# A change to a kernel

A Trainium2 kernel in Tile for eight cores. Each change is traced through the code before it is run; then its result is given, and at the end why.

## The inputs

From the reference program:

~~~python
kernel_name = 'mk_seq_preln_d1_jaxref_r4_7b0c52'
~~~

The reference program's inputs, by name, type and shape, before any split over the cores:

~~~text
L0_attn_x: bfloat16 [2, 2048, 256]
L0_attn_Wq: bfloat16 [256, 256]
L0_attn_Wk: bfloat16 [256, 256]
L0_attn_Wv: bfloat16 [256, 256]
L0_attn_Wb: bfloat16 [256, 4]
L0_attn_conv_q: bfloat16 [256, 1, 4]
L0_attn_conv_k: bfloat16 [256, 1, 4]
L0_attn_conv_v: bfloat16 [256, 1, 4]
L0_attn_g: bfloat16 [64]
L0_attn_Wo: bfloat16 [256, 256]
L0_ffn_centroids: bfloat16 [8, 256]
L0_ffn_routing_bias: bfloat16 [8]
L0_ffn_Wfc_r: bfloat16 [8, 1024, 256]
L0_ffn_Wproj_r: bfloat16 [8, 256, 1024]
L0_ffn_Wfc_sh: bfloat16 [2, 1024, 256]
L0_ffn_Wproj_sh: bfloat16 [2, 256, 1024]
~~~

## The kernel

This version passes the check below. Parts that the changes do not touch are left out, as marked.

~~~python
import numpy as np
import ml_dtypes
import concourse.bass as bass
from concourse import mybir
from concourse.libnrt import PhysicalAddress
from concourse.replica_groups import get_dma_mask_from_physical, logical_to_physical_core_id
AF = mybir.ActivationFunctionType
ALU = mybir.AluOpType
AX = mybir.AxisListType
BF = mybir.dt.bfloat16
F32 = mybir.dt.float32
GROUPS = [list(range(8))]
def input_shard_spec():
    c8 = ("core_a", "core_b", "hbm")
    return {
        "L0_ffn_Wfc_r": (c8, None, None),
        "L0_ffn_Wproj_r": (c8, None, None),
        "L0_ffn_Wfc_sh": ("core_a", ("core_b", "hbm"), None),
        "L0_ffn_Wproj_sh": ("core_a", None, ("core_b", "hbm")),
    }
def _consts():
    i = np.arange(128)
    I, J = i[:, None], i[None, :]
    b64 = (I // 64) == (J // 64)
    c = {}
    c["ident"] = np.eye(128)
    c["head"] = b64.astype(float)
    c["ones"] = np.ones((128, 128))
    hi = float(np.float32(ml_dtypes.bfloat16(64e-5)))
    c["he_hi"] = b64 * hi
    c["he_lo"] = b64 * (64e-5 - hi)
    low = ((I // 64) == (J // 64)) & (J < I)
    m8 = ((I // 8) == (J // 8)) & (J < I)
    c["nl8"] = -(m8.astype(float))
    c["nu8"] = -(m8.T.astype(float))
    c["off8t"] = -((low & ((I // 16) == (J // 16)) & ((I // 8) != (J // 8))).T.astype(float))
    c["off16"] = -((low & ((I // 16) != (J // 16))).astype(float))
    c["idm2"] = -2 * np.eye(128)
    c["tri"] = (I < J).astype(float)
    c["iota1"] = np.tile(np.arange(1, 65), (128, 1))
    c["iota65"] = np.tile(np.arange(65, 129), (128, 1))
    c["io8"] = np.tile(np.arange(8), (128, 4))
    c["sel4"] = np.stack([(i == r) for r in (0, 1, 64, 65)], 1).astype(float)
    c["chunk2"] = np.stack([(i // 64 == r) for r in (0, 1)], 1).astype(float)
    off = {}
    cols = []
    pos = 0
    for k, v in c.items():
        off[k] = (pos, v.shape[1])
        cols.append(v)
        pos += v.shape[1]
    return np.concatenate(cols, 1).astype(ml_dtypes.bfloat16), off
def _percore():
    t = np.zeros((8, 128, 48), np.float32)
    for r in range(8):
        b, s = r // 4, r % 4
        for q in range(8):
            m = 1.0 if (q // 4 == b and q < r) else 0.0
            t[r, :, 16 + q] = m if q else 0.0
            t[r, :, 24 + q] = m
            t[r, :, 32 + q] = (1.0 - m) if q else 0.0
        t[r, :, 8] = 1.0 if s > 0 else 0.0
        t[r, :, 40] = 1.0
        t[r, :, 41] = 1.0 if b == 1 else 0.0
        t[r, :, 42] = -3.0
    return t.reshape(8 * 128, 48)
def kernel(tc, ins, outs):
# ... lines 68 to 71 left out
    pdram = nc.inline_tensor(_percore(), name="kpercore")
    pid = nc.sync.partition_id()
    with (
        tc.sbuf_pool(name="sb", bufs=1) as sb,
        tc.psum_pool(name="ps", bufs=8) as pp,
    ):
        _n = [0]
        TAGS = {"ksq": "s1", "Ysb": "s1", "xn": "s2", "Pk": "s2", "diag": "s3", "lr0": "s3", "qkvT": "s4", "lr1": "s4"}
        KEEP = ("x", "pc", "cst", "idt", "xf", "xfb", "xfT", "cent", "rb", "mv2", "rs2", "s_pj", "ob", "acc", "g_sh", "g_fc0", "g_fc1", "g_pj0", "g_pj1")
        at_cm = tc.sbuf_pool(name="at", bufs=1)
        at = at_cm.__enter__()
        def T(shape, dt=BF, name="t"):
            _n[0] += 1
            return (sb if name in KEEP else at).tile(shape, dt, name=f"{name}_{_n[0]}", tag=TAGS.get(name, f"{name}_{_n[0]}"))
        def P(shape, dt=F32):
            _n[0] += 1
            return pp.tile(shape, dt, name=f"ps_{_n[0]}", tag="b")
        def H(shape, dt=F32):
            _n[0] += 1
            return pp.tile(shape, dt, name=f"ph_{_n[0]}", tag="b")
        E = mybir.EngineType
# ... lines 93 to 95 left out
        nc.gpsimd.memset(wsrc[:], 0.0)
        mv = T([128, 5, 2], F32, "mv")
        nc.gpsimd.memset(mv[:], 1.0)
        eps = T([128, 1], F32, "eps")
        nc.gpsimd.memset(eps[:], 1e-5)
        z0 = T([128, 1], F32, "z0")
        nc.gpsimd.memset(z0[:], 0.0)
        x_sb = T([128, 4, 256], BF, "x")
        idt = T([128, 128], BF, "idt")
# ... lines 105 to 118 left out
        def ld_cw(i, q):
            q.dma_start(out=cw_b[:, i], in_=ins["L0_attn_conv_" + "qkv"[i]][:, :, :].rearrange("(k p) o j -> p k (o j)", p=128))
        def ld_w(i, q):
            q.dma_start(out=wqkv[:, i], in_=ins["L0_attn_W" + "qkv"[i]][:, :].rearrange("(k p) c -> p k c", p=128))
# ... lines 123 to 125 left out
        for hf in range(2):
            nc.sync.dma_start(out=x_sb[:, 2 * hf:2 * hf + 2],
                              in_=x[bass.ds(pid * 512 + 256 * hf, 256), :].rearrange("(t p) d -> p t d", p=128))
        nc.sync.dma_start(out=xh[:], in_=x[bass.ds((pid * 512 + 4093) % 4096, 3), :])
        ld_cw(2, nc.gpsimd)
        ld_cw(0, nc.gpsimd)
        ld_w(2, nc.sync)
        nc.sync.dma_start(out=pc[:], in_=pdram[:, :][bass.ds(pid * 128, 128), :])
        ld_w(0, nc.sync)
        nc.sync.dma_start(out=fs_n[:], in_=ins["L0_ffn_Wfc_sh"][0].rearrange("(t p) d -> p t d", p=128))
        nc.sync.dma_start(out=ps_n[:], in_=ins["L0_ffn_Wproj_sh"][0].rearrange("(t p) f -> p t f", p=128))
        nc.sync.dma_start(out=fr_n[:], in_=ins["L0_ffn_Wfc_r"][0].rearrange("(t p) d -> p t d", p=128))
        nc.sync.dma_start(out=cst[:, 128:], in_=cdram[:, 128:])
        nc.sync.dma_start(out=pr_n[:], in_=ins["L0_ffn_Wproj_r"][0].rearrange("(t p) f -> p t f", p=128))
        def C(k):
            o, w = coff[k]
            return cst[:, o:o + w]
        ident = idt[:]
        nc.scalar.preload_act_table_set("natural_log_exp_and_others")
        def warm(n, dep=None):
            wps = P([128, 512])
            for i in range(n):
                nc.tensor.matmul(wps[:], wsrc[:, 0:128], wsrc[:], start=True, stop=True)
        warm(16)
        def cp(eng, out, in_):
            if eng is nc.scalar:
                eng.copy(out, in_)
            else:
                eng.tensor_copy(out, in_)
        I32 = mybir.dt.int32
        def rsqrt(out, xin, n, np_=128, iters=2):
            y = T([128, n], F32, "nr_y")
            a = T([128, n], F32, "nr_a")
            t = T([128, n], F32, "nr_t")
            y, a, t = y[0:np_], a[0:np_], t[0:np_]
            V = nc.vector
            V.tensor_scalar(y.bitcast(I32), xin.bitcast(I32), 1, None, ALU.logical_shift_right)
            V.tensor_scalar(y.bitcast(I32), y.bitcast(I32), -1, 0x5F3759DF, ALU.mult, ALU.add)
            V.tensor_scalar(a, xin, -0.5, None, ALU.mult)
            for it in range(iters):
                V.tensor_tensor(t, y, y, ALU.mult)
                V.tensor_tensor(t, t, a, ALU.mult)
                V.scalar_tensor_tensor(out if it == iters - 1 else y, t, 1.5, y, ALU.add, ALU.mult)
        diag = T([128, 3, 2, 4, 128], BF, "diag")
        cw = T([128, 4], F32, "cw")
        nc.gpsimd.tensor_copy(cw[:], cw_b[:, 1, 0])
        for j in range(4):
            nc.scalar.activation(diag[:, 1, 0, j], ident, AF.Copy, scale=cw[:, j:j + 1])
        def diag_pool(i, ct):
            n = len(ct)
            nc.gpsimd.tensor_tensor(diag[:, i, ct[0]:ct[-1] + 1].rearrange("p a b c -> p (a b) c"),
                                    ident.unsqueeze(1).to_broadcast([128, 4 * n, 128]),
                                    cw_b[:, i, ct[0]:ct[-1] + 1].rearrange("p a b -> p (a b)").unsqueeze(2).to_broadcast([128, 4 * n, 128]),
                                    ALU.mult)
# ... lines 180 to 186 left out
        nc.gpsimd.dma_start(out=cent[:], in_=ins["L0_ffn_centroids"][:, :])
        nc.gpsimd.dma_start(out=rb_b[:], in_=ins["L0_ffn_routing_bias"][:].partition_broadcast(128))
        st = T([128, 5, 6], F32, "st")
        rs = T([128, 5], F32, "rs")
        xn = T([128, 4, 256], BF, "xn")
        xnh = T([3, 256], BF, "xnh")
        for t in range(4):
            nc.vector.bn_stats(st[:, t], x_sb[:, t])
            nc.vector.bn_aggr(mv[:, t], st[:, t])
        nc.vector.bn_stats(st[0:3, 4], xh[:])
        nc.vector.bn_aggr(mv[0:3, 4], st[0:3, 4])
        for sl, np_ in ((slice(0, 4), 128), (slice(4, 5), 3)):
            nc.scalar.activation(rs[0:np_, sl], mv[0:np_, sl, 1], AF.Ln, bias=eps[0:np_, 0:1])
            nc.scalar.activation(rs[0:np_, sl], rs[0:np_, sl], AF.Exp, scale=-0.5)
        tc.keep_in_program_order(nc.scalar.preload_act_table_set("silu_and_others"))
        xnT = T([128, 2, 516], BF, "xnT")
        pts = []
        for t in range(4):
            nc.vector.tensor_scalar(xn[:, t], x_sb[:, t], mv[:, t, 0:1], rs[:, t:t + 1], ALU.subtract, ALU.mult)
            pt = H([128, 2, 128], BF)
            pts.append(pt)
            for k in range(2):
                nc.tensor.transpose(pt[:, k], xn[:, t, k * 128:k * 128 + 128], ident)
        for t in range(4):
            cp(nc.vector if t < 3 else nc.scalar, xnT[:, :, 4 + 128 * t:132 + 128 * t], pts[t][:])
        nc.vector.tensor_tensor(rs[0:3, 4:5], rs[0:3, 4:5], pc[0:3, 8:9], ALU.mult)
        nc.vector.tensor_scalar(xnh[:], xh[:], mv[0:3, 4, 0:1], rs[0:3, 4:5], ALU.subtract, ALU.mult)
        s_sh = T([128, 2, 2, 256], BF, "s_sh")
        s_fc = T([128, 2, 1024], BF, "s_fc")
        s_pj = T([128, 8, 256], BF, "s_pj")
        def w_sh(eng):
            pt = P([128, 2, 256], BF)
            for k in range(2):
                for f in range(2):
                    nc.tensor.transpose(pt[:, k, f * 128:f * 128 + 128], fs_n[:, f, k * 128:k * 128 + 128], ident)
            cp(eng, s_sh[:, 0], pt[:])
            pt = P([128, 2, 256], BF)
            for f in range(2):
                for k in range(2):
                    nc.tensor.transpose(pt[:, f, k * 128:k * 128 + 128], ps_n[:, k, f * 128:f * 128 + 128], ident)
            cp(eng, s_sh[:, 1], pt[:])
        def w_fc(k, eng):
            for h in range(2):
                pt = P([128, 4, 128], BF)
                for f in range(4):
                    nc.tensor.transpose(pt[:, f], fr_n[:, 4 * h + f, k * 128:k * 128 + 128], ident)
                cp(eng, s_fc[:, k, h * 512:h * 512 + 512], pt[:].rearrange("p f c -> p (f c)"))
        def w_pj(h, eng):
            pt = P([128, 2, 256], BF)
            for f in range(2):
                for k in range(2):
                    nc.tensor.transpose(pt[:, f, k * 128:k * 128 + 128], pr_n[:, k, (2 * h + f) * 128:(2 * h + f) * 128 + 128], ident)
            cp(eng, s_pj[:, 2 * h:2 * h + 2], pt[:])
        g_sh = T([128, 8, 1024], BF, "g_sh")
        g_fc = [T([128, 8, 1024], BF, "g_fc%d" % k) for k in range(2)]
        g_pj = [T([128, 8, 1024], BF, "g_pj%d" % k) for k in range(2)]
        bc_list = [(g_sh, s_sh[:].rearrange("p a b c -> p (a b c)")),
                   (g_fc[0], s_fc[:, 0]), (g_fc[1], s_fc[:, 1]),
                   (g_pj[0], s_pj[:, 0:4].rearrange("p a b -> p (a b)")),
                   (g_pj[1], s_pj[:, 4:8].rearrange("p a b -> p (a b)"))]
        def gather(dst, src):
            with tc.collective(replica_groups=GROUPS, shared_outs=[dst[:]], sems=1) as cc:
                (recv,) = cc.sems
                inc = cc.remote_dma_broadcast_einops(dst[:], src, remote_sem=recv, repeat="R p f -> S p R f")
                cc.wait_inc(recv, 16, acquire=[dst[:]])
        qkvT = T([128, 3, 2, 516], BF, "qkvT")
        for i in (1, 2, 0):
            for ct in range(2):
# ... lines 255 to 258 left out
                if ct == 0:
                    nc.vector.tensor_copy(qkvT[:, i, ct, 4:516], pq[:])
                else:
                    nc.scalar.copy(qkvT[:, i, ct, 4:516], pq[:])
            if i == 2:
# ... lines 264 to 283 left out
        def h64(ap):
            return ap.rearrange("p t (h d) -> p (t h) d", h=4)
        def bc(ap, n):
            return ap.unsqueeze(2).to_broadcast([128, n, 64])
        def conv_tok(i, hf, dst):
            pk = P([128, 2, 256])
            for t2 in range(2):
                t = 2 * hf + t2
                for ct in range(2):
                    for j in range(4):
                        nc.tensor.matmul(pk[:, t2, ct * 128:ct * 128 + 128],
                                         qkvT[:, i, ct, t * 128 + j + 1:t * 128 + j + 129], diag[:, i, ct, j],
                                         start=(j == 0), stop=(j == 3))
            nc.scalar.activation(dst[:, 2 * hf:2 * hf + 2], pk[:], AF.Silu)
        for hf in (1, 0):
# ... lines 299 to 309 left out
        for hf in range(2):
            conv_tok(2, hf, vt)
        w_fc(0, nc.scalar)
        for ct in range(2):
# ... lines 314 to 333 left out
        def H2():
            return H([128, 2, 128])
        def sq(name):
            return [T([128, 2, 128], BF, name + str(s)) for s in range(2)]
        L8, L8T, G, o8T, o16 = sq("L8"), sq("L8T"), sq("G"), sq("o8T"), sq("o16")
        AA = []
# ... lines 340 to 369 left out
        def mm(out, terms):
            for t in range(2):
                for n, (l, r) in enumerate(terms):
                    lt = l[:, t] if len(l.shape) == 3 else l
                    rt = r[:, t] if len(r.shape) == 3 else r
                    nc.tensor.matmul(out[:, t], lt, rt, start=(n == 0), stop=(n == len(terms) - 1))
        def stage(d1, t1, d2=None, t2=None):
            for s in range(2):
                p1 = H2()
                mm(p1, t1(s))
                if d2 is None:
                    if s == 0:
                        nc.scalar.copy(d1[s][:], p1[:])
                    else:
                        nc.vector.tensor_copy(d1[s][:], p1[:])
                else:
                    nc.scalar.copy(d1[s][:], p1[:])
                    p2 = H2()
# ... lines 388 to 394 left out
        Y, Q4T = sq("Y"), sq("Q4T")
        stage(Q4T, lambda s: [(P2[s][:], P2T[s][:]), (ident, ident)], Y, lambda s: [(P2T[s][:], G[s][:]), (ident, G[s][:])])
        X, XT = sq("X8"), sq("X8T")
        stage(X, lambda s: [(Q4T[s][:], Y[s][:])], XT, lambda s: [(Y[s][:], Q4T[s][:])])
# ... lines 399 to 402 left out
        wo = T([128, 2, 256], BF, "wo")
        nc.vector.tensor_scalar(wo[:], wo_b[:], g32[:, 0:1], None, ALU.mult)
        Pm = sq("Pm")
        stage(Pm, lambda s: [(o8T[s][:], X[s][:])])
        D, DT = sq("D"), sq("DT")
        stage(DT, lambda s: [(Pm[s][:], XT[s][:]), (ident, XT[s][:])], D, lambda s: [(XT[s][:], Pm[s][:]), (ident, X[s][:])])
        N, NT = sq("N"), sq("NT")
        stage(N, lambda s: [(DT[s][:], o16[s][:])], NT, lambda s: [(o16[s][:], DT[s][:])])
        Q2T, Y2 = sq("Q2T"), sq("Y2")
        stage(Q2T, lambda s: [(N[s][:], NT[s][:]), (ident, ident)], Y2, lambda s: [(NT[s][:], D[s][:]), (ident, D[s][:])])
        Xf = sq("Xf")
        for s in range(2):
            p1 = H2()
            mm(p1, [(Q2T[s][:], Y2[s][:])])
            (nc.scalar.mul(Xf[s][:], p1[:], 3.0) if s == 0 else nc.vector.tensor_scalar(Xf[s][:], p1[:], 3.0, None, ALU.mult))
        Ysb = T([128, 4, 256], BF, "Ysb")
        Pk = T([128, 4, 256], BF, "Pk")
        Pv = T([128, 4, 256], BF, "Pv")
        pco = H([128, 2, 2, 8])
        pys = []
        for t in range(4):
            py = H([128, 256])
            nc.tensor.matmul(py[:], Xf[t // 2][:, t % 2], kn[:, t], start=True, stop=False)
            nc.tensor.matmul(py[:], C("idm2"), kn[:, t], start=False, stop=True)
            pys.append(py)
        for t in range(4):
            nc.scalar.copy(Ysb[:, t], pys[t][:])
            pv_eng = nc.gpsimd if t < 2 else nc.vector
            nc.vector.tensor_tensor(Pk[:, t], Ysb[:, t], kb[:, t], ALU.mult)
            pv_eng.tensor_tensor(Pv[:, t], Ysb[:, t], vb[:, t], ALU.mult)
        tc.keep_in_program_order(nc.scalar.preload_act_table_set("natural_log_exp_and_others"))
        for t in range(4):
            for ab, src in ((0, Pk), (1, Pv)):
                for ct in range(2):
                    nc.tensor.matmul(pco[:, ab, ct, 2 * t:2 * t + 2], src[:, t, ct * 128:ct * 128 + 128], C("chunk2"),
                                     start=True, stop=True)
        ca = T([128, 2, 8], F32, "ca")
        cb = T([128, 2, 8], F32, "cb")
        cAB = T([128, 2, 2, 9], F32, "cAB")
        cA, cB = cAB[:, 0], cAB[:, 1]
        zer = T([128, 8], F32, "zer")
        nc.gpsimd.memset(zer[:], 0.0)
        nc.gpsimd.memset(cA[:, :, 0:1], 1.0)
        nc.gpsimd.memset(cB[:, :, 0:1], 0.0)
        nc.vector.tensor_scalar(ca[:], pco[:, 0], -1.0, 1.0, ALU.mult, ALU.add)
        nc.vector.tensor_copy(cb[:], pco[:, 1])
        for ct in range(2):
            nc.vector.tensor_tensor_scan(cA[:, ct, 1:9], ca[:, ct], zer[:], 1.0, ALU.mult, ALU.add)
        for ct in range(2):
            nc.vector.tensor_tensor_scan(cB[:, ct, 1:9], ca[:, ct], cb[:, ct], 0.0, ALU.mult, ALU.add)
        exd = T([128, 8, 4], F32, "exd")
        with tc.collective(replica_groups=GROUPS, shared_outs=[exd[:]], sems=1) as cc:
            (recv,) = cc.sems
            inc = cc.remote_dma_broadcast_einops(exd[:], cAB[:].rearrange("p a c n -> p (a c) n")[:, :, 8], remote_sem=recv,
                                                 repeat="R p f -> S p R f")
            cc.wait_inc(recv, 16, acquire=[exd[:]])
        def spec(ap):
            return ap.rearrange("p k (n c) -> p k n c", c=64)[:, :, :, 0:2]
        pqs = H([128, 2, 16])
        for ct in range(2):
            nc.tensor.matmul(pqs[:, ct].rearrange("p (n c) -> p n c", c=2), C("head"),
                             qe[:, ct].rearrange("p (n c) -> p n c", c=64)[:, :, 0:2], start=True, stop=True)
        rqf = rq[:].rearrange("p k n c -> p (k n c)")
        nc.scalar.activation(rqf, pqs[:].rearrange("p k n -> p (k n)"), AF.Ln, bias=z0[:, 0:1], scale=1.0)
        nc.scalar.activation(rqf, rqf, AF.Exp, scale=-0.5)
        pvs = H([128, 2, 16])
        for ct in range(2):
            for t in range(4):
                nc.tensor.matmul(pvs[:, ct, 4 * t:4 * t + 4], vb[:, t, ct * 128:ct * 128 + 128], C("sel4"), start=True, stop=True)
        qn = T([128, 2, 8, 2], F32, "qn")
        nc.vector.tensor_tensor(qn[:], spec(qT[:]), rq[:], ALU.mult)
        sp = T([128, 2, 8, 3], BF, "sp")
        nc.vector.tensor_tensor(sp[:, :, :, 2:3], spec(kbT[:])[:, :, :, 1:2], spec(knT[:])[:, :, :, 0:1], ALU.mult)
        nc.vector.tensor_tensor(sp[:, :, :, 0:2], qn[:], spec(knT[:]), ALU.mult)
        pal = H([128, 24])
        for ct in range(2):
            nc.tensor.matmul(pal[:], C("ones"), sp[:, ct].rearrange("p n c -> p (n c)"), start=(ct == 0), stop=(ct == 1))
        wu = T([128, 2, 2, 8, 2], F32, "wu")
        nc.vector.tensor_copy(wu[:, 0], spec(kbT[:]))
# ... lines 482 to 487 left out
        nc.vector.tensor_tensor(tmp8[:], w4[:, :, :, 0], al[:, :, 2].unsqueeze(1).to_broadcast([128, 4, 8]), ALU.mult)
        nc.vector.tensor_tensor(w4[:, :, :, 1], w4[:, :, :, 1], tmp8[:], ALU.add)
        for i in range(2):
            nc.vector.tensor_tensor(wu[:, i], wu[:, i], al[:, :, 0:2].unsqueeze(1).to_broadcast([128, 2, 8, 2]), ALU.mult)
# ... lines 492 to 502 left out
        for a in range(2):
            nc.vector.tensor_tensor(fAB[:, a], ev[:, a], pc[:, 16 + 8 * a:24 + 8 * a].unsqueeze(1).to_broadcast([128, 2, 8]), ALU.mult)
        nc.vector.tensor_tensor(fAB[:, 0], fAB[:, 0], pc[:, 32:40].unsqueeze(1).to_broadcast([128, 2, 8]), ALU.add)
        sS = T([128, 2, 8], F32, "sS")
        Sd = T([128, 2, 8], F32, "Sd")
        nc.vector.tensor_tensor_scan(sS[:].rearrange("p c r -> p (c r)"), fAB[:, 0].rearrange("p c r -> p (c r)"),
                                     fAB[:, 1].rearrange("p c r -> p (c r)"), 0.0, ALU.mult, ALU.add)
        for ct in range(2):
            nc.vector.scalar_tensor_tensor(Sd[:, ct], cA[:, ct, 0:8], sS[:, ct, 7:8], cB[:, ct, 0:8], ALU.mult, ALU.add)
        ou = [T([128, 2, 256], BF, "ou%d" % i) for i in range(2)]
        osq = [T([128, 2, 256], BF, "osq%d" % i) for i in range(2)]
        oh = [T([128, 2, 256], BF, "oh%d" % i) for i in range(2)]
        lr = [T([128, 2, 256], F32, "lr%d" % i) for i in range(2)]
        lb = [T([128, 2, 256], BF, "lb%d" % i) for i in range(2)]
        x2p = []
        st2 = T([128, 4, 6], F32, "st2")
        mv2 = T([128, 4, 2], F32, "mv2")
        ve2 = T([128, 4], F32, "ve2")
        rs2 = T([128, 4], F32, "rs2")
        for hf in range(2):
            n4 = slice(4 * hf, 4 * hf + 4)
            nc.vector.tensor_tensor(ou[hf][:].rearrange("p k (n c) -> p k n c", c=64),
                                    qT[:, :, 256 * hf:256 * hf + 256].rearrange("p k (n c) -> p k n c", c=64),
                                    Sd[:, :, n4].unsqueeze(3).to_broadcast([128, 2, 4, 64]), ALU.mult)
            so = ou[hf][:].rearrange("p k (n c) -> p k n c", c=64)[:, :, :, 0:2]
            nc.vector.tensor_tensor(so, so, adds[:, :, n4], ALU.add)
            nc.vector.tensor_tensor(osq[hf][:], ou[hf][:], ou[hf][:], ALU.mult)
        for hf in range(2):
            pss = P([128, 2, 256])
            nc.tensor.matmul(pss[:], C("he_hi"), qe[:, :, 256 * hf:256 * hf + 256], start=True, stop=False)
            nc.tensor.matmul(pss[:], C("he_lo"), qe[:, :, 256 * hf:256 * hf + 256], start=False, stop=False)
            nc.tensor.matmul(pss[:], C("head"), osq[hf][:], start=False, stop=True)
            nc.scalar.activation(lr[hf][:], pss[:], AF.Ln, bias=z0[:, 0:1], scale=1.0 / 64)
            nc.scalar.activation(lb[hf][:], lr[hf][:], AF.Exp, scale=-0.5)
            nc.vector.tensor_tensor(oh[hf][:], ou[hf][:], lb[hf][:], ALU.mult)
        for hf in range(2):
            pw = P([128, 2, 256])
            x2p.append(pw)
            for t2 in range(2):
                t = 2 * hf + t2
                nc.tensor.matmul(pw[:, t2], ident, x_sb[:, t], start=True, stop=False)
                for ct in range(2):
                    nc.tensor.matmul(pw[:, t2], oh[hf][:, ct, t2 * 128:t2 * 128 + 128], wo[:, ct], start=False, stop=(ct == 1))
            h2 = slice(2 * hf, 2 * hf + 2)
            for t in (2 * hf, 2 * hf + 1):
                nc.vector.bn_stats(st2[:, t], pw[:, t % 2])
                nc.vector.bn_aggr(mv2[:, t], st2[:, t])
            nc.scalar.activation(rs2[:, h2], mv2[:, h2, 1], AF.Ln, bias=eps[:, 0:1])
            nc.scalar.activation(rs2[:, h2], rs2[:, h2], AF.Exp, scale=-0.5)
        tc.keep_in_program_order(nc.scalar.preload_act_table_set("gelu_and_others"))
        xf = T([128, 4, 256], F32, "xf")
        xfb = T([128, 4, 256], BF, "xfb")
        xfT = T([128, 2, 512], BF, "xfT")
        pts = [H([128, 2, 128], BF) for t in range(4)]
        def xfb_t(t):
            nc.vector.tensor_scalar(xfb[:, t], x2p[t // 2][:, t % 2], mv2[:, t, 0:1], rs2[:, t:t + 1], ALU.subtract, ALU.mult)
            for k in range(2):
                nc.tensor.transpose(pts[t][:, k], xfb[:, t, k * 128:k * 128 + 128], ident)
        def xfT_t(t):
            nc.vector.tensor_copy(xfT[:, :, 128 * t:128 * t + 128], pts[t][:])
        xfb_t(0)
        xfb_t(1)
        xfT_t(0)
        xfb_t(2)
        xfT_t(1)
        xfb_t(3)
        xfT_t(2)
        xfT_t(3)
        at_cm.__exit__(None, None, None)
        wk_cm = tc.sbuf_pool(name="wk", bufs=1, reuse_waits="tile")
        wk = wk_cm.__enter__()
        def W(shape, dt=BF, name="w", tag=None):
            _n[0] += 1
            return wk.tile(shape, dt, name=f"{name}_{_n[0]}", tag=tag or f"{name}_{_n[0]}")
        def fc_w(e, k, f):
            if e < 8:
                return g_fc[k][:, e, f * 128:f * 128 + 128]
            r = (e - 8) * 4 + f // 2
            return g_sh[:, r, k * 256 + (f % 2) * 128:k * 256 + (f % 2) * 128 + 128]
        def pj_w(e, f):
            if e < 8:
                return g_pj[f // 4][:, e, (f % 4) * 256:(f % 4) * 256 + 256]
            r = (e - 8) * 4 + f // 2
            return g_sh[:, r, 512 + (f % 2) * 256:512 + (f % 2) * 256 + 256]
        io8 = C("io8").rearrange("p (t e) -> p t e", t=4)
        hs = [W([128, 8, 512], BF, "hs%d" % i) for i in range(2)]
        def fc1_sh(i):
            for f in range(8):
                p1 = P([128, 512])
                for k in range(2):
                    nc.tensor.matmul(p1[:], fc_w(8 + i, k, f), xfT[:, k], start=(k == 0), stop=(k == 1))
                nc.scalar.activation(hs[i][:, f], p1[:], AF.Gelu)
        ya = []
        def fc2_sh(i, ts):
            for t in ts:
                if i == 0 and t % 2 == 0:
                    ya.append(P([128, 2, 256]))
                for f in range(8):
                    nc.tensor.matmul(ya[t // 2][:, t % 2], hs[i][:, f, t * 128:t * 128 + 128], pj_w(8 + i, f),
                                     start=(i == 0 and t % 2 == 0 and f == 0), stop=False)
        V = nc.vector
        xfl = W([128, 4, 256], BF, "xfl")
        xlT = W([128, 2, 512], BF, "xlT")
        cT = W([128, 2, 8], BF, "cT")
        for t in range(4):
            V.tensor_scalar(xf[:, t], x2p[t // 2][:, t % 2], mv2[:, t, 0:1], rs2[:, t:t + 1], ALU.subtract, ALU.mult)
            V.tensor_tensor(xfl[:, t], xf[:, t], xfb[:, t], ALU.subtract)
        acc = T([128, 4, 256], F32, "acc")
        for hf in range(2):
            V.tensor_tensor(acc[:, 2 * hf:2 * hf + 2], x2p[hf][:], xf[:, 2 * hf:2 * hf + 2], ALU.add)
        fc1_sh(0)
        pc8 = H([128, 2, 8], BF)
        for k in range(2):
            nc.tensor.transpose(pc8[:, k], cent[:, k * 128:k * 128 + 128], ident[0:8, 0:8])
        V.tensor_copy(cT[:], pc8[:])
        for t in range(4):
            pt = H([128, 2, 128], BF)
            for k in range(2):
                nc.tensor.transpose(pt[:, k], xfl[:, t, k * 128:k * 128 + 128], ident)
            V.tensor_copy(xlT[:, :, 128 * t:128 * t + 128], pt[:])
        pr = H([128, 4, 8])
        for t in range(4):
            for n, (a, k) in enumerate(((xfT, 0), (xfT, 1), (xlT, 0), (xlT, 1))):
                nc.tensor.matmul(pr[:, t], a[:, k, t * 128:t * 128 + 128], cT[:, k], start=(n == 0), stop=(n == 3))
        raw = W([128, 4, 8], F32, "raw")
        bal = W([128, 4, 8], F32, "bal")
        mx = W([128, 4, 8], F32, "mx")
        mi = W([128, 4, 8], mybir.dt.uint32, "mi")
        V.tensor_tensor(bal[:], pr[:], rb[:].unsqueeze(1).to_broadcast([128, 4, 8]), ALU.add)
        V.tensor_copy(raw[:], pr[:])
        for t in range(4):
# ... lines 634 to 646 left out
            nc.tensor.matmul(pk[:, 4 + t], C("ones"), sel[:, t], start=True, stop=True)
        rank = W([128, 4, 8], F32, "rank")
# ... lines 649 to 655 left out
        SW = [W([128, 8, 64], BF, "SW%d" % t) for t in range(4)]
        def onehot(out, t, io):
            V.tensor_tensor(out, io.unsqueeze(1).to_broadcast([128, 8, 64]),
                            rank[:, t].unsqueeze(2).to_broadcast([128, 8, 64]), ALU.is_equal)
# ... lines 660 to 665 left out
        V.reduce_sum(sg[:].rearrange("p j t -> p (j t)"), ohr[:].rearrange("p j t e -> p (j t) e"), axis=AX.X)
        nc.scalar.activation(sg[:], sg[:], AF.Tanh, scale=0.5)
        V.tensor_tensor(w2[:, 0], sg[:, 0], sg[:, 1], ALU.subtract)
        nc.scalar.activation(w2[:, 0], w2[:, 0], AF.Tanh, scale=0.25)
        V.tensor_scalar(w2[:, 1], w2[:, 0], -0.5, 0.5, ALU.mult, ALU.add)
        V.tensor_scalar(w2[:, 0], w2[:, 0], 0.5, 0.5, ALU.mult, ALU.add)
        V.tensor_tensor(ohr[:], oh2[:], w2[:].unsqueeze(3).to_broadcast([128, 2, 4, 8]), ALU.mult)
        wt = W([128, 4, 8], F32, "wt")
        V.tensor_tensor(wt[:], ohr[:, 0], ohr[:, 1], ALU.add)
        def weigh(eng, t):
            eng.tensor_tensor(SW[t][:], S1[t][:], wt[:, t].unsqueeze(2).to_broadcast([128, 8, 64]), ALU.mult)
# ... lines 677 to 679 left out
        fc2_sh(0, range(4))
        yT = [W([128, 2, 4, 2, 64], BF, "yT%d" % i) for i in range(2)]
        for i in range(2):
            nc.gpsimd.memset(yT[i][:], 0.0)
        _, ns = nc.values_load_multi_w_load_instructions(reg[0:1, 0:8], engines=[E.PE, E.DVE, E.Activation],
                                                         min_val=1, max_val=64)
        RR = []
        for eng, st_, m in ((nc.tensor, 64, 4), (nc.scalar, 64, 8), (nc.vector, 64, 8), (nc.vector, 128, 8)):
            rs_ = [eng.shape_register(i) for i in range(8)] if len(RR) < 3 else [eng.shape_register(8 + i) for i in range(8)]
            for g in range(2):
                eng.move_shape(rs_[4 * g:4 * g + 4], [[(1, ns[4 * g + i]), (st_, m)] for i in range(4)])
            RR.append(rs_)
        RP, RA, RV, RV2 = RR
        xgs, hes, Ps, ys = {}, {}, {}, {}
        def shp(ap, R, e):
            return ap if R is None else ap.shape_from_register(R[e])
        def pr_gather(p, S, pg):
            xgs[p] = W([128, 2, 2, 4, 64], BF, "xg", tag="xg%d" % (p % 2))
            for k in range(2):
                for t in range(4):
                    nc.tensor.matmul(pg[k][:, t], xfb[:, t, k * 128:k * 128 + 128], S[t][:, 2 * p:2 * p + 2],
                                     start=True, stop=True)
                cp(nc.scalar if k == 0 else V, xgs[p][:, k].rearrange("p e t c -> p t e c"), pg[k][:])
        def ex_fc1(e, p1s, dyn=True):
            hes[e] = W([128, 8, 4, 64], BF, "he", tag="he%d" % (e % 2))
            R, A = (RP, RA) if dyn else (None, None)
            for f2 in range(4):
                p1 = p1s(f2)
                for f in range(2):
                    for k in range(2):
                        nc.tensor.matmul(shp(p1[:, f], R, e), fc_w(e, k, 2 * f2 + f),
                                         shp(xgs[e // 2][:, k, e % 2], R, e), start=(k == 0), stop=(k == 1))
                nc.scalar.activation(shp(hes[e][:, 2 * f2:2 * f2 + 2].rearrange("p f t c -> p (f t) c"), A, e),
                                     shp(p1[:].rearrange("p f t c -> p (f t) c"), A, e), AF.Gelu)
        def ex_fc2(e, p2, dyn=True):
            R = RP if dyn else None
            for k in range(2):
                for f in range(8):
                    nc.tensor.matmul(shp(p2[:, k], R, e), pj_w(e, f)[:, k * 128:k * 128 + 128],
                                     shp(hes[e][:, f], R, e), start=(f == 0), stop=(f == 7))
            V.tensor_copy(shp(yT[(e // 2) % 2][:, :, :, e % 2].rearrange("p k t c -> p (k t) c"), RV2 if dyn else None, e),
                          shp(p2[:].rearrange("p k t c -> p (k t) c"), RV if dyn else None, e))
        def pr_P(p, S, pp_):
            for t in range(4):
                nc.tensor.transpose(pp_[:, t], S[t][:, 2 * p:2 * p + 2].rearrange("p e c -> p (e c)"), ident)
            Ps[p] = W([128, 4, 128], BF, "P", tag="P%d" % (p % 2))
            V.tensor_copy(Ps[p][:], pp_[:])
        def pr_ytr(p, py):
            ys[p] = W([128, 4, 256], BF, "y", tag="y%d" % (p % 2))
            for hf in range(2):
                for t in (2 * hf, 2 * hf + 1):
                    for k in range(2):
                        nc.tensor.transpose(py[:, t, k * 128:k * 128 + 128],
                                            yT[p % 2][:, k, t].rearrange("p e c -> p (e c)"), ident)
                cp(nc.scalar if hf == 0 else V, ys[p][:, 2 * hf:2 * hf + 2], py[:, 2 * hf:2 * hf + 2])
        def pr_scatter(p, dst, first=False):
            for t in range(4):
                nc.tensor.matmul(dst[t // 2][:, t % 2], Ps[p][:, t], ys[p][:, t], start=(first and t % 2 == 0),
                                 stop=(p == 3 and t % 2 == 1))
        def PG():
            return [P([128, 4, 2, 64]) for k in range(2)]
        def P1(f2):
            return P([128, 2, 4, 64])
        fc2_sh(1, range(0, 2))
        pr_gather(0, S1, PG())
        fc2_sh(1, range(2, 4))
        for e in range(8):
            p = e // 2
            ex_fc1(e, P1)
            if e % 2 == 0:
# ... lines 750 to 753 left out
                pr_P(p, SW, P([128, 4, 128], BF))
            else:
                if p:
                    pr_ytr(p - 1, P([128, 4, 256], BF))
# ... lines 758 to 763 left out
        big = nc.values_load(reg[0:1, 8:9], engines=[E.PE, E.Activation, E.DVE, E.Pool], min_val=0, max_val=128)
        with tc.If(big > 64):
            for t in range(4):
                onehot(S1[t][:], t, C("iota65"))
# ... lines 768 to 772 left out
            for p in range(4):
                pr_gather(p, S1, [q[:].rearrange("p f t c -> p (f t c)").rearrange("p (t e c) -> p t e c", t=4, e=2) for q in pa])
                for e in (2 * p, 2 * p + 1):
                    ex_fc1(e, lambda f2: pa[f2 % 2], dyn=False)
                    ex_fc2(e, pa[0], dyn=False)
                pr_P(p, SW, pc_)
                pr_ytr(p, pb)
                pr_scatter(p, yx, first=(p == 0))
            for hf in range(2):
                V.tensor_tensor(acc[:, 2 * hf:2 * hf + 2], yx[hf][:], acc[:, 2 * hf:2 * hf + 2], ALU.add)
        ob = T([128, 4, 256], BF, "ob")
        for hf in range(2):
            V.tensor_tensor(ob[:, 2 * hf:2 * hf + 2], ya[hf][:], acc[:, 2 * hf:2 * hf + 2], ALU.add)
        ms.__exit__(None, None, None)
        of = W([128, 8, 1024], BF, "of")
        ofl = outs[0][:, :, :].flatten_outer_dims().rearrange("(r t p) d -> p r t d", r=8, p=128)
        ofv = of[:].rearrange("p r (t d) -> p r t d", t=4)
        with tc.collective(replica_groups=GROUPS, shared_outs=[of[:]], sems=2) as cc:
            for arm in tc.SwitchCoreId([E.Pool, E.SP], n=128):
                base, rank = arm.logical - arm.logical % 8, arm.logical % 8
                def phys(r):
                    return logical_to_physical_core_id(base + r, arm.node_id_4)
                dst = PhysicalAddress.from_phys(phys(0), node_id=arm.node_id_4)
                if rank:
                    cc.remote_dma(of[:, rank], ob[:].rearrange("p t d -> p (t d)"), remote_sem=cc.sems[rank // 4], pid=dst.pnc,
                                  routing_id=dst.rid, dma_engine_mask=get_dma_mask_from_physical(phys(rank), phys(0)))
                else:
                    cc.wait_entry_barrier(synchronizes=[of[:]])
                    nc.sync.dma_start(out=ofl[:, 0], in_=ob[:])
                    for g, rs_ in enumerate((range(1, 4), range(4, 8))):
                        got = sum(get_dma_mask_from_physical(phys(r), phys(0)).bit_count() for r in rs_)
                        cc.wait_inc(cc.sems[g], got, acquire=[of[:, rs_[0]:rs_[-1] + 1]])
                        nc.sync.dma_start(out=ofl[:, rs_[0]:rs_[-1] + 1], in_=ofv[:, rs_[0]:rs_[-1] + 1])
        wk_cm.__exit__(None, None, None)
~~~

## The check

Each version is built for the chip and then run in the instruction-level simulator with its race detector on. The run must end, and the outputs must be finite and agree with the reference within bounds. A version can fail by a data race, a semaphore race, a deadlock, NaN or inf, wrong values, a read of memory that it has not written, or a refusal by the build. The simulator fills memory that was never written with NaN and refuses most reads of bytes that still belong to an earlier tile. Tile gives a tile its slot at its first write; tiles of one tag take their slots in the order in which the code first writes them, while other ready work may be reordered; a deadlock over slots is found when the kernel is built. The race detector takes semaphore waits and drains, with what follows from them, as order. Queue order serves between TensorE's matmuls and transposes, except in the row-tile case below; on another engine it does not order a compute instruction's write after an earlier compute instruction's read, whatever the distance. It also counts as data races, when nothing orders them, two engines on one PSUM bank and 32-partition quadrant, reads included; two matmuls from different row tiles of one tiling mode into one bank and quadrant; and two Pool instructions in which different Q7 cores both read or both write the same 16 partitions, the cores being counted from each operand's start partition. A wait on an engine's compute instruction covers its earlier compute instructions. Most reads of SBUF or PSUM bytes last written under another tensor's name are refused, padding included.

## Change 1, to the kernel above

~~~diff
--- before.py
+++ after.py
@@ -42,6 +42,8 @@
     c["io8"] = np.tile(np.arange(8), (128, 4))
     c["sel4"] = np.stack([(i == r) for r in (0, 1, 64, 65)], 1).astype(float)
     c["chunk2"] = np.stack([(i // 64 == r) for r in (0, 1)], 1).astype(float)
+    c["nchunk2"] = -c["chunk2"]
+    c["pini"] = np.tile(np.repeat([1.0, 0.0], 16)[None, :], (128, 1))
     off = {}
     cols = []
     pos = 0
@@ -141,7 +143,7 @@
             o, w = coff[k]
             return cst[:, o:o + w]
         ident = idt[:]
-        nc.scalar.preload_act_table_set("natural_log_exp_and_others")
+        nc.scalar.preload_act_table_set("abs_reciprocal_sqrt_and_small")
         def warm(n, dep=None):
             wps = P([128, 512])
             for i in range(n):
@@ -196,8 +198,7 @@
         nc.vector.bn_stats(st[0:3, 4], xh[:])
         nc.vector.bn_aggr(mv[0:3, 4], st[0:3, 4])
         for sl, np_ in ((slice(0, 4), 128), (slice(4, 5), 3)):
-            nc.scalar.activation(rs[0:np_, sl], mv[0:np_, sl, 1], AF.Ln, bias=eps[0:np_, 0:1])
-            nc.scalar.activation(rs[0:np_, sl], rs[0:np_, sl], AF.Exp, scale=-0.5)
+            nc.scalar.activation(rs[0:np_, sl], mv[0:np_, sl, 1], AF.Abs_reciprocal_sqrt, bias=eps[0:np_, 0:1])
         tc.keep_in_program_order(nc.scalar.preload_act_table_set("silu_and_others"))
         xnT = T([128, 2, 516], BF, "xnT")
         pts = []
@@ -430,26 +431,25 @@
             pv_eng = nc.gpsimd if t < 2 else nc.vector
             nc.vector.tensor_tensor(Pk[:, t], Ysb[:, t], kb[:, t], ALU.mult)
             pv_eng.tensor_tensor(Pv[:, t], Ysb[:, t], vb[:, t], ALU.mult)
-        tc.keep_in_program_order(nc.scalar.preload_act_table_set("natural_log_exp_and_others"))
+        tc.keep_in_program_order(nc.scalar.preload_act_table_set("abs_reciprocal_sqrt_and_small"))
+        nc.tensor.matmul(pco[:].rearrange("p a c n -> p (a c n)"), C("ones")[0:1], C("pini")[0:1], start=True, stop=False)
         for t in range(4):
             for ab, src in ((0, Pk), (1, Pv)):
                 for ct in range(2):
-                    nc.tensor.matmul(pco[:, ab, ct, 2 * t:2 * t + 2], src[:, t, ct * 128:ct * 128 + 128], C("chunk2"),
-                                     start=True, stop=True)
-        ca = T([128, 2, 8], F32, "ca")
-        cb = T([128, 2, 8], F32, "cb")
+                    nc.tensor.matmul(pco[:, ab, ct, 2 * t:2 * t + 2], src[:, t, ct * 128:ct * 128 + 128],
+                                     C("chunk2" if ab else "nchunk2"), start=False, stop=(t == 3 and ab == 1 and ct == 1))
         cAB = T([128, 2, 2, 9], F32, "cAB")
         cA, cB = cAB[:, 0], cAB[:, 1]
         zer = T([128, 8], F32, "zer")
         nc.gpsimd.memset(zer[:], 0.0)
         nc.gpsimd.memset(cA[:, :, 0:1], 1.0)
         nc.gpsimd.memset(cB[:, :, 0:1], 0.0)
-        nc.vector.tensor_scalar(ca[:], pco[:, 0], -1.0, 1.0, ALU.mult, ALU.add)
+        for ct in range(2):
+            nc.vector.tensor_tensor_scan(cA[:, ct, 1:9], pco[:, 0, ct], zer[:], 1.0, ALU.mult, ALU.add)
+        cb = T([128, 2, 8], F32, "cb")
         nc.vector.tensor_copy(cb[:], pco[:, 1])
         for ct in range(2):
-            nc.vector.tensor_tensor_scan(cA[:, ct, 1:9], ca[:, ct], zer[:], 1.0, ALU.mult, ALU.add)
-        for ct in range(2):
-            nc.vector.tensor_tensor_scan(cB[:, ct, 1:9], ca[:, ct], cb[:, ct], 0.0, ALU.mult, ALU.add)
+            nc.vector.tensor_tensor_scan(cB[:, ct, 1:9], pco[:, 0, ct], cb[:, ct], 0.0, ALU.mult, ALU.add)
         exd = T([128, 8, 4], F32, "exd")
         with tc.collective(replica_groups=GROUPS, shared_outs=[exd[:]], sems=1) as cc:
             (recv,) = cc.sems
@@ -463,8 +463,7 @@
             nc.tensor.matmul(pqs[:, ct].rearrange("p (n c) -> p n c", c=2), C("head"),
                              qe[:, ct].rearrange("p (n c) -> p n c", c=64)[:, :, 0:2], start=True, stop=True)
         rqf = rq[:].rearrange("p k n c -> p (k n c)")
-        nc.scalar.activation(rqf, pqs[:].rearrange("p k n -> p (k n)"), AF.Ln, bias=z0[:, 0:1], scale=1.0)
-        nc.scalar.activation(rqf, rqf, AF.Exp, scale=-0.5)
+        nc.scalar.activation(rqf, pqs[:].rearrange("p k n -> p (k n)"), AF.Abs_reciprocal_sqrt, bias=z0[:, 0:1], scale=1.0)
         pvs = H([128, 2, 16])
         for ct in range(2):
             for t in range(4):
@@ -512,13 +511,18 @@
         ou = [T([128, 2, 256], BF, "ou%d" % i) for i in range(2)]
         osq = [T([128, 2, 256], BF, "osq%d" % i) for i in range(2)]
         oh = [T([128, 2, 256], BF, "oh%d" % i) for i in range(2)]
-        lr = [T([128, 2, 256], F32, "lr%d" % i) for i in range(2)]
         lb = [T([128, 2, 256], BF, "lb%d" % i) for i in range(2)]
         x2p = []
         st2 = T([128, 4, 6], F32, "st2")
         mv2 = T([128, 4, 2], F32, "mv2")
         ve2 = T([128, 4], F32, "ve2")
         rs2 = T([128, 4], F32, "rs2")
+        nb2 = T([128, 4], F32, "nb2")
+        xfb = T([128, 4, 256], BF, "xfb")
+        def nbias(sl):
+            nc.vector.scalar_tensor_tensor(nb2[:, sl], mv2[:, sl, 0], -1.0, rs2[:, sl], ALU.mult, ALU.mult)
+        def xfb_act(t):
+            nc.scalar.activation(xfb[:, t], x2p[t // 2][:, t % 2], AF.Identity, bias=nb2[:, t:t + 1], scale=rs2[:, t:t + 1])
         for hf in range(2):
             n4 = slice(4 * hf, 4 * hf + 4)
             nc.vector.tensor_tensor(ou[hf][:].rearrange("p k (n c) -> p k n c", c=64),
@@ -532,8 +536,7 @@
             nc.tensor.matmul(pss[:], C("he_hi"), qe[:, :, 256 * hf:256 * hf + 256], start=True, stop=False)
             nc.tensor.matmul(pss[:], C("he_lo"), qe[:, :, 256 * hf:256 * hf + 256], start=False, stop=False)
             nc.tensor.matmul(pss[:], C("head"), osq[hf][:], start=False, stop=True)
-            nc.scalar.activation(lr[hf][:], pss[:], AF.Ln, bias=z0[:, 0:1], scale=1.0 / 64)
-            nc.scalar.activation(lb[hf][:], lr[hf][:], AF.Exp, scale=-0.5)
+            nc.scalar.activation(lb[hf][:], pss[:], AF.Abs_reciprocal_sqrt, bias=z0[:, 0:1], scale=1.0 / 64)
             nc.vector.tensor_tensor(oh[hf][:], ou[hf][:], lb[hf][:], ALU.mult)
         for hf in range(2):
             pw = P([128, 2, 256])
@@ -547,25 +550,27 @@
             for t in (2 * hf, 2 * hf + 1):
                 nc.vector.bn_stats(st2[:, t], pw[:, t % 2])
                 nc.vector.bn_aggr(mv2[:, t], st2[:, t])
-            nc.scalar.activation(rs2[:, h2], mv2[:, h2, 1], AF.Ln, bias=eps[:, 0:1])
-            nc.scalar.activation(rs2[:, h2], rs2[:, h2], AF.Exp, scale=-0.5)
-        tc.keep_in_program_order(nc.scalar.preload_act_table_set("gelu_and_others"))
+                if t == 2:
+                    nbias(slice(0, 2))
+            nc.scalar.activation(rs2[:, h2], mv2[:, h2, 1], AF.Abs_reciprocal_sqrt, bias=eps[:, 0:1])
+            if hf == 0:
+                xfb_act(0)
         xf = T([128, 4, 256], F32, "xf")
-        xfb = T([128, 4, 256], BF, "xfb")
         xfT = T([128, 2, 512], BF, "xfT")
         pts = [H([128, 2, 128], BF) for t in range(4)]
-        def xfb_t(t):
+        def xfb_dve(t):
             nc.vector.tensor_scalar(xfb[:, t], x2p[t // 2][:, t % 2], mv2[:, t, 0:1], rs2[:, t:t + 1], ALU.subtract, ALU.mult)
+        def xfT_t(t):
             for k in range(2):
                 nc.tensor.transpose(pts[t][:, k], xfb[:, t, k * 128:k * 128 + 128], ident)
-        def xfT_t(t):
             nc.vector.tensor_copy(xfT[:, :, 128 * t:128 * t + 128], pts[t][:])
-        xfb_t(0)
-        xfb_t(1)
+        xfb_dve(1)
+        nbias(slice(2, 4))
+        xfb_act(2)
+        tc.keep_in_program_order(nc.scalar.preload_act_table_set("gelu_and_others"))
         xfT_t(0)
-        xfb_t(2)
+        xfb_dve(3)
         xfT_t(1)
-        xfb_t(3)
         xfT_t(2)
         xfT_t(3)
         at_cm.__exit__(None, None, None)
@@ -726,11 +731,10 @@
             V.tensor_copy(Ps[p][:], pp_[:])
         def pr_ytr(p, py):
             ys[p] = W([128, 4, 256], BF, "y", tag="y%d" % (p % 2))
+            for t in range(4):
+                for k in range(2):
+                    nc.tensor.transpose(py[:, t, k * 128:k * 128 + 128], yT[p % 2][:, k, t].rearrange("p e c -> p (e c)"), ident)
             for hf in range(2):
-                for t in (2 * hf, 2 * hf + 1):
-                    for k in range(2):
-                        nc.tensor.transpose(py[:, t, k * 128:k * 128 + 128],
-                                            yT[p % 2][:, k, t].rearrange("p e c -> p (e c)"), ident)
                 cp(nc.scalar if hf == 0 else V, ys[p][:, 2 * hf:2 * hf + 2], py[:, 2 * hf:2 * hf + 2])
         def pr_scatter(p, dst, first=False):
             for t in range(4):
@@ -787,20 +791,25 @@
         of = W([128, 8, 1024], BF, "of")
         ofl = outs[0][:, :, :].flatten_outer_dims().rearrange("(r t p) d -> p r t d", r=8, p=128)
         ofv = of[:].rearrange("p r (t d) -> p r t d", t=4)
-        with tc.collective(replica_groups=GROUPS, shared_outs=[of[:]], sems=2) as cc:
+        with tc.collective(replica_groups=GROUPS, shared_outs=[of[:]], sems=4) as cc:
             for arm in tc.SwitchCoreId([E.Pool, E.SP], n=128):
                 base, rank = arm.logical - arm.logical % 8, arm.logical % 8
                 def phys(r):
                     return logical_to_physical_core_id(base + r, arm.node_id_4)
                 dst = PhysicalAddress.from_phys(phys(0), node_id=arm.node_id_4)
-                if rank:
-                    cc.remote_dma(of[:, rank], ob[:].rearrange("p t d -> p (t d)"), remote_sem=cc.sems[rank // 4], pid=dst.pnc,
-                                  routing_id=dst.rid, dma_engine_mask=get_dma_mask_from_physical(phys(rank), phys(0)))
-                else:
+                for hf in range(2):
+                    hs_ = slice(512 * hf, 512 * hf + 512)
+                    if rank:
+                        cc.remote_dma(of[:, rank, hs_], ob[:, 2 * hf:2 * hf + 2].rearrange("p t d -> p (t d)"),
+                                      remote_sem=cc.sems[2 * hf + rank // 4], pid=dst.pnc, routing_id=dst.rid,
+                                      dma_engine_mask=get_dma_mask_from_physical(phys(rank), phys(0)))
+                if rank == 0:
                     cc.wait_entry_barrier(synchronizes=[of[:]])
                     nc.sync.dma_start(out=ofl[:, 0], in_=ob[:])
-                    for g, rs_ in enumerate((range(1, 4), range(4, 8))):
-                        got = sum(get_dma_mask_from_physical(phys(r), phys(0)).bit_count() for r in rs_)
-                        cc.wait_inc(cc.sems[g], got, acquire=[of[:, rs_[0]:rs_[-1] + 1]])
-                        nc.sync.dma_start(out=ofl[:, rs_[0]:rs_[-1] + 1], in_=ofv[:, rs_[0]:rs_[-1] + 1])
+                    for hf in range(2):
+                        for g, rs_ in enumerate((slice(1, 4), slice(4, 8))):
+                            got = sum(get_dma_mask_from_physical(phys(r), phys(0)).bit_count() for r in range(rs_.start, rs_.stop))
+                            cc.wait_inc(cc.sems[2 * hf + g], got, acquire=[of[:, rs_, 512 * hf:512 * hf + 512]])
+                            for t in (2 * hf, 2 * hf + 1):
+                                nc.sync.dma_start(out=ofl[:, rs_, t], in_=ofv[:, rs_, t])
         wk_cm.__exit__(None, None, None)
~~~

### Trace

1. The hunks, in order.
- `_consts`: adds `nchunk2` (2 columns) and `pini` (32 columns) to the constant table.
- The first table preload names `abs_reciprocal_sqrt_and_small`. The `rs` chain becomes one ACTIVATE per slice instead of Ln then Exp.
- The `pco` block: one initialising matmul over 32 columns, 16 accumulating matmuls, `ca` removed, the scans read PSUM.
- `rq`: one ACTIVATE from `pqs`.
- `lr` removed, `nb2` added in pool `at`, `xfb` created earlier, helpers `nbias` and `xfb_act` added.
- `lb`: one ACTIVATE from `pss`.
- The statistics loop: `nbias(slice(0, 2))` at `t == 2`, `xfb_act(0)` at `hf == 0`; afterwards the order of `xfb`, transposes and copies.
- `pr_ytr`: eight transposes first, then two copies.
- Final collective: four semaphores, half rows per remote DMA, per-`t` output DMAs.

2. Constants. `pini` repeats [1, 0] 16 times each, so columns 0-15 are 1 and 16-31 are 0, in 128 identical rows. `nchunk2` is the negation of `chunk2`, values 0 and -1, exact in bf16. `coff` advances by each array's width, so `C` finds them. The declared width of `cst` and the load of `cdram` include left-out lines; the visible load `cst[:, 128:]` is open-ended and reaches whatever width those lines give.

3. `pco`. `pco[:].rearrange("p a c n -> p (a c n)")` is 2*2*8 = 32 columns, 128 bytes, inside one bank. The operands `C("ones")[0:1]` and `C("pini")[0:1]` are [1,128] and [1,32], K = 1, output [128,32]. Row 0 gives 1 for a=0 and 0 for a=1. With `start=True` this clears the bits of the bank and sets those of its 32 columns. Then t=0, ab=0, ct=0 adds `-chunk sum` to columns 0-1; the last trip, t=3, ab=1, ct=1, adds to columns 30-31. Do the later matmuls, all `start=False`, find set bits? Yes: all 32 columns were written first, and the Trainium skill's PSUM page says a matmul without `first_mm` adds where the bit is set, and that matmuls complete in issue order. Result: a-part is 1 minus the sum, the old `ca`; b-part is the sum.

4. Could the K=1 matmul collide with the full-array ones as another row tile? It starts at partition 0 as they do, so all sit at row position 0. The conflict in the check needs different row tiles of one tiling mode, which these are not.

5. Scans. `tensor_tensor_scan(cA[:, ct, 1:9], pco[:, 0, ct], zer[:], ...)` has one PSUM input and one SBUF input. The cB scan pairs `pco[:, 0, ct]` with `cb`, copied to SBUF beforehand. One PSUM tensor input per VectorE instruction keeps within the PSUM page's limit. `zer` and the zero columns of `cA` and `cB` are set before use. `ca` has no reader left in the printed lines.

6. Single-step rsqrt. `rs`, `rq`, `lb` and `rs2` each become |scale*x + bias|^-0.5 with positive arguments, equal in formula to exp(-0.5 ln). `lb` is bf16, and the shorter path writes it straight from PSUM. `eps` and `z0` were set at the start. The Trainium skill gives no accuracy for this function; no error is visible from the lines.

7. `nb2`. Its only writer is `nbias`: `scalar_tensor_tensor(nb2[:, sl], mv2[:, sl, 0], -1.0, rs2[:, sl], ...)`. Its only reader is `xfb_act`: `bias=nb2[:, t:t + 1]`. Does every read follow the write of its column in trace order? Running the statistics loop by hand:
- hf=0, `h2` = 0:2. t=0: bn_stats, bn_aggr; `if t == 2` is false. t=1: likewise false. Then `rs2[:, 0:2]` is written. Then `if hf == 0: xfb_act(0)` issues an ACTIVATE reading `x2p[0][:, 0]`, `rs2[:, 0:1]` and `nb2[:, 0:1]`.
- hf=1, `h2` = 2:4. t=2: bn_stats, bn_aggr, and now `nbias(slice(0, 2))` writes `nb2[:, 0:2]`. t=3 follows. `rs2[:, 2:4]` is written; `hf == 0` is false.
- After the loop: `xfb_dve(1)`, `nbias(slice(2, 4))`, `xfb_act(2)`.

8. So `xfb_act(0)` is traced before any write to `nb2`. Could scheduling put `nbias(0:2)` ahead? Dependencies are taken from the order in which instructions are traced: the ACTIVATE is a reader and the later `nbias` is a write after that read. The write therefore waits for the reader, never the reverse. No left-out line falls between the allocation `nb2 = T([128, 4], F32, "nb2")` and this read, and no memset of `nb2` is printed there. The tag is unique, so no earlier tile of that tag supplied data. At the read the tile has not even had its first write, which is what gives it a slot. The read meets bytes never written under that name.

9. The other `nb2` use. `xfb_act(2)` reads column 2 after `nbias(slice(2, 4))`, which follows `rs2[:, 2:4]` and `mv2[:, 2:4]`; that one is in order. `xfb_dve(1)` and `xfb_dve(3)` use `mv2` and `rs2` only. All four `xfb` parts are traced before their transposes in `xfT_t(t)`.

10. PSUM slots here. The two `pss` are followed by two `pw`, kept through `x2p`, then four `pts`, first written in the order 0, 1, 2, 3. Live are two plus four of eight, so no cycle arises.

11. `pr_ytr`: all eight transposes fill `py` (four t by 256 bf16 = 2 KiB, one bank), then ScalarE copies t 0-1 and VectorE t 2-3. Both copies follow the PE writes, and the two readers share a bank that Tile serialises within a tensor.

12. Collective. Rank 5, hf=1 sends `ob[:, 2:4]` to `of[:, 5, 512:1024]` with semaphore 2 + 1 = 3. Rank 0 waits on `sems[2 * hf + g]`: hf=0 uses 0 and 1, hf=1 uses 2 and 3, g=0 covering ranks 1-3 and g=1 covering 4-7. Each count sums the mask bits of exactly the senders on that semaphore, and each acquires the same columns. The loads of t = 2hf and 2hf+1 read 256-column parts 0-1 or 2-3, inside what was acquired.

13. Weighing: all checked hunks close except the statistics loop. There `xfb_act(0)` consumes `nb2[:, 0:1]` one half-trip before `nbias(slice(0, 2))` produces it, on every schedule and every core. The forecast is a refusal over reading memory not yet written; NaN reaching `xfb` would be the same fault seen later.

Verdict before the run: it reads memory that it has not written, or goes out of bounds (chance of passing: 3 in 100).

### Result

The version read memory that it had not written, or went out of bounds.

~~~text
concourse.bass_interp.WorkerFailure: Worker process crashed during simulation: 1 (exit code 1), 3 (exit code 1), 4 (exit code 1), 5 (exit code 1), 6 (exit code 1), 7 (exit code 1), 8 (exit code 1)
Worker 1 raised RuntimeError: Attempt to read data for sbuf tensor nb2_201_841 (id: 131) accessed memory that's uninitialized
(The other workers' errors are in this exception's `raised`, and on stderr.)
~~~

## Trying a fix

Steps 7 and 8 found this fault: the message's `nb2_201_841`, read by worker 1 in SBUF, is `nb2`, taken by `xfb_act(0)` at `hf == 0`. The call must follow `nbias(slice(0, 2))`; the end of trip 1 does, with that line left where it is.

~~~diff
--- before.py
+++ after.py
@@ -554,5 +554,5 @@
                     nbias(slice(0, 2))
             nc.scalar.activation(rs2[:, h2], mv2[:, h2, 1], AF.Abs_reciprocal_sqrt, bias=eps[:, 0:1])
-            if hf == 0:
+            if hf == 1:
                 xfb_act(0)
         xf = T([128, 4, 256], F32, "xf")
~~~

Trip 1 now writes `nb2[:, 0:2]` at t = 2, from `mv2` and `rs2` of trip 0, before `xfb_act(0)` reads column 0. Nothing is allocated anew, and both `x2p` tiles stay live anyway. What may still show is a fault hidden so far: the K = 1 matmul into `pco`, the new activation function, or the four-semaphore collective. The trace closes the first and last, so a pass is likely. Chance of passing: 84 in 100.

The patched version passed the check.

The run confirms the order: with the call moved to `hf == 1`, the check passes (not run on a chip). The patch cures the fault and keeps every part of the change. A call directly after `nbias(slice(0, 2))` would also be traced after the write. No hunk was tested alone.

## Why change 1 failed

The rule comes from the check: for most reads, bytes must be written under a tensor's name before they are read, and Tile derives dependencies from the traced order, so it cannot pull a later write ahead of the read. Before the change there was no `nb2`: `xfb_t` passed `mv2` and `rs2`, both already written, straight to VectorE.

A chip would be harmed. The ScalarE page gives `out = func(scale * in + bias)`, so leftover SBUF bytes would be added as the bias to the first 128-token part of `xfb`. That is not run.

The trace in hindsight. The forecast was right, and for the true cause. Steps 7 and 8 decided it. Recounted: 32 columns of `pco`, the last matmul at columns 30-31, `py` at 4 x 256 x 2 = 2048 bytes, semaphore 2 + 1 = 3 for rank 5 at `hf` 1. Step 12 calls the DMAs from `of` to the output loads; they are stores, and the columns that it gives for them are right. Step 2 left the width of `cst` to left-out lines. Step 6 left the accuracy of `AF.Abs_reciprocal_sqrt` open; the patched version, which keeps it and the `pco` and collective changes, settles both for the simulator only, the accuracy within the bounds of the check.

To carry over. When a loop body is software-pipelined so that a value is computed under a condition such as `if t == 2`, list for each slice of the new tile the trip of its write and the trip of its first read, and check that the write is traced first.
